# A change to a kernel

A Trainium2 kernel in raw Bass. Each change is traced through the code before it is run; then its result is given, and at the end why.

## The kernel

This version passes the check below.

~~~python
from contextlib import ExitStack
import concourse.bass as bass
from concourse import mybir
F32 = mybir.dt.float32
I32 = mybir.dt.int32
U8 = mybir.dt.uint8
ALU = mybir.AluOpType
ACT = mybir.ActivationFunctionType
P = 128
FIELDS = 32
QUADS = P // FIELDS
BATCH = 512
DIM = 256
CHUNKS = DIM // P
GROUPS = BATCH // QUADS
SLOTS = FIELDS // QUADS
H1 = 512
H2 = 256
N1 = H1 // P
N2 = H2 // P
DENSE = 16
ROW_BYTES = DIM * 4
BLOCK = 128
BLOCKS = BATCH // BLOCK
BLOCK_GROUPS = BLOCK // QUADS
HOTS = (0, 4, 4, 4)
HOT = max(HOTS)
HOT_CHUNKS = 8
HOT_BATCH = BATCH - BLOCK
UNIT = tuple((l, b) for b in range(BLOCKS - 1) for l in range(HOT - HOTS[b + 1], HOT))
UNITS = len(UNIT)
UNIT_STEPS = HOT_CHUNKS * CHUNKS
MASKS = 3
COLD = tuple(FIELDS - hot for hot in HOTS)
OWN = tuple(QUADS * cold for cold in COLD)
BLOCK_FETCHES = tuple(BLOCK_GROUPS - hot for hot in HOTS)
FIRST_FETCH = tuple(sum(BLOCK_FETCHES[:b]) for b in range(BLOCKS))
FETCHES = sum(BLOCK_FETCHES)
PAIRS = FETCHES // 2
RING = 24
PARTS = tuple((BLOCK_GROUPS * b + first, BLOCK_GROUPS * b + end) for b in range(BLOCKS)
              for first, end in (((0, 16), (16, 32)) if b < BLOCKS - 1 else
                                 ((0, 8), (8, 16), (16, 24), (24, 32))))
SET = 32
SETS = BLOCK // SET
FIRST_SET = len(PARTS) - SETS
HALF = FIELDS // 2
FOURS = HALF // QUADS
PACKED = FOURS + 1
MOVED = ((2, 11, 20, 0), (1, 7, 24, 1), (0, 3, 28, 2))
MOVED_ALONE = HALF - 1
MOVES = len(MOVED) + FOURS
SINGLE = (43, 83, 109)
SP_ROWS = 320
ACT_ROWS = P * len(SINGLE) - SP_ROWS
ACT_ROW_PAIRS = range(10, 42)
LOAD = 32
GATHERED = tuple(n for n in range(FETCHES) if n not in SINGLE)
FIRST_IDLE_PASSES = 26
IDLE_PASSES = 6
SET_AT = {52: 0, 54: 1}
def block_of(fetch):
    return max(b for b in range(BLOCKS) if fetch >= FIRST_FETCH[b])
def group_of(fetch):
    b = block_of(fetch)
    return BLOCK_GROUPS * b + fetch - FIRST_FETCH[b]
def groups_by(pair):
    fetch = 2 * pair + 2
    return group_of(fetch) if fetch < FETCHES else GROUPS
def last_pair(b):
    return (FIRST_FETCH[b] + BLOCK_FETCHES[b]) // 2 - 1
def dots_by_pair():
    at = {}
    for part, (_, end) in enumerate(PARTS[:-2]):
        ready = next(pair for pair in range(PAIRS) if groups_by(pair) >= end)
        if part >= FIRST_SET:
            first, pieces = ready + 1, ((0, 4), (4, 8))
        elif end == BLOCK_GROUPS * (BLOCKS - 1):
            first, pieces = ready + 2, ((0, 4), (4, 8))
        else:
            first, pieces = ready + 2, ((0, 2), (2, 4), (4, 6), (6, 8))
        for i, piece in enumerate(pieces):
            at.setdefault(first + i, []).append((part, piece))
    return at
DOTS_AT = dots_by_pair()
MOVE_AT = {22: 0, 36: 1, 47: 2}
def mlp_stages():
    at = {}
    for n in range(2 * N1):
        at.setdefault(24 + n, []).append(("h1", 0, n // 2, n % 2, 2))
    for m in range(N2):
        at.setdefault(33 + m, []).append(("h2", 0, m))
    at.setdefault(36, []).append(("y", 0))
    for n in range(N1):
        at.setdefault(38 + n, []).append(("h1", 1, n // 2, n % 2, 2))
    for m in range(2, N1):
        at.setdefault(41 + m, []).append(("h1", 1, m, 0, 1))
    for m in range(N2):
        at.setdefault(46, []).append(("h2", 1, m))
    at.setdefault(48, []).append(("y", 1))
    for m in range(N1):
        at.setdefault(48 + m, []).append(("h1", 2, m, 0, 1))
    for m in range(N2):
        at.setdefault(53, []).append(("h2", 2, m))
    at.setdefault(55, []).append(("y", 2))
    return at
MLP_AT = mlp_stages()
def lookups_by_pair():
    at = {}
    pair = 1
    for unit in range(UNITS):
        first = 0
        for steps in (5, 5, 6) if unit in (0, 1, 2, 7, 8, 9) else (4, 4, 4, 4):
            at[pair] = (unit, first, first + steps)
            first += steps
            pair += 1
    return at
LOOKUP_AT = lookups_by_pair()
UNIT_END = {unit: pair for pair, (unit, _, end) in LOOKUP_AT.items() if end == UNIT_STEPS}
FIRST_USE = {l: min(n for n, (table, _) in enumerate(UNIT) if table == l) for l, _ in UNIT}
UNIT_START = {unit: pair for pair, (unit, first, _) in LOOKUP_AT.items() if first == 0}
LOAD_AT = {1: ("table", 1, 0), 2: ("table", 1, 1), 4: ("table", 2, 0), 5: ("table", 2, 1), 6: ("ids", 1),
           7: ("table", 3, 0), 8: ("table", 3, 1), 9: ("ids", 2),
           **{10 + n: ("w1_packed", n) for n in range(PACKED)}, 16: ("w2",),
           **{24 + n: ("w1", n) for n in range(SLOTS)}}
def tower_kernel(nc, ids, single_ids, hot_ids, hot_tables, tables, dense, w1, w1_packed, w2, vectors, y):
    with ExitStack() as ctx:
        def sb(name, shape, dt=F32):
            return ctx.enter_context(nc.sbuf_tensor(name, shape, dt))
        def psum(name, shape):
            return ctx.enter_context(nc.psum_tensor(name, shape, F32))
        def sem(name):
            return ctx.enter_context(nc.semaphore(name))
        ids_sb = sb("ids_sb", [P, 2, FETCHES], I32)
        idx = sb("idx", [P, FETCHES], I32)
        ident = sb("ident", [P, P])
        rows = sb("rows", [P, RING, DIM])
        single_sb = sb("single_sb", [1, 2, SP_ROWS + ACT_ROWS], I32)
        row_at = sb("row_at", [1, SP_ROWS + ACT_ROWS], I32)
        single_rows = sb("single_rows", [P, len(SINGLE), DIM])
        hot_ids_sb = sb("hot_ids_sb", [P, BLOCKS - 1, HOT, BLOCK], I32)
        hot_number_i = sb("hot_number_i", [P, HOT_CHUNKS], I32)
        hot_number = sb("hot_number", [P, HOT_CHUNKS])
        hot_sb = sb("hot_sb", [P, HOT, HOT_CHUNKS, DIM])
        mask = sb("mask", [P, MASKS, HOT_CHUNKS, BLOCK])
        hot_xt = sb("hot_xt", [P, CHUNKS, HOT_BATCH, HOT])
        xt = sb("xt", [P, 2, CHUNKS, 2, QUADS, FIELDS])
        last_xt = sb("last_xt", [P, BLOCKS - 1, CHUNKS, HOT, QUADS, FIELDS])
        z = sb("z", [P, SLOTS, BATCH])
        z_alone = sb("z_alone", [P, BATCH - BLOCK])
        w1_sb = sb("w1_sb", [P, SLOTS, H1])
        w1_packed_sb = sb("w1_packed_sb", [P, PACKED, H1])
        w2_sb = sb("w2_sb", [P, N1, H2])
        vec_sb = sb("vec_sb", [P, N1 + 2 * N2])
        h1 = sb("h1", [P, N1, BLOCK])
        sums = sb("sums", [P, SETS, H1])
        adder = sb("adder", [P, SET])
        h2 = sb("h2", [P, N2, BLOCK])
        y_row = sb("y_row", [1, BATCH])
        single_u8 = single_rows[:].bitcast(U8)
        tables_u8 = tables.rearrange("r d -> (r d)").bitcast(U8)
        b1 = vec_sb[:, 0:N1]
        b2 = vec_sb[:, N1:N1 + N2]
        w3 = vec_sb[:, N1 + N2:N1 + 2 * N2]
        xt_ps = psum("xt_ps", [P, 2, CHUNKS, 2, P])
        gram_ps = psum("gram_ps", [P, 3, 16, FIELDS])
        hot_ps = psum("hot_ps", [P, 4, BLOCK])
        act_ps = psum("act_ps", [P, 4, BLOCK])
        dve_ps = psum("dve_ps", [P, 4, BLOCK])
        h1_ps = [act_ps[:, 0, :], dve_ps[:, 0, :], act_ps[:, 1, :], dve_ps[:, 1, :]]
        h2_ps = [act_ps[:, 2, :], dve_ps[:, 2, :]]
        y_ps = dve_ps[0:1, 3, :]
        hot_bank = hot_ps[:].rearrange("p a b -> p (a b)")
        last_banks = [gram_ps[:, n].rearrange("p a b -> p (a b)")[:, 0:H1 // 2]
                      for n in ((len(PARTS) - 2) % 3, (len(PARTS) - 3) % 3)]
        ids_loaded = sem("ids_loaded")
        single_loaded = sem("single_loaded")
        hot_ids_loaded = [sem(f"hot_ids_loaded_{n}") for n in range(BLOCKS - 1)]
        hot_loaded = [[sem(f"hot_loaded_{l}_{n}") for n in range(2)] for l in range(HOT)]
        dense_loaded = sem("dense_loaded")
        w1_loaded = sem("w1_loaded")
        w1_packed_loaded = sem("w1_packed_loaded")
        z_zeroed = sem("z_zeroed")
        dense_alone_loaded = sem("dense_alone_loaded")
        moved = [sem(f"moved_{b}") for b in range(BLOCKS - 1)]
        w2_loaded = sem("w2_loaded")
        vec_loaded = sem("vec_loaded")
        idx_ready = sem("idx_ready")
        row_summed = sem("row_summed")
        row_at_ready = sem("row_at_ready")
        ident_zeroed = sem("ident_zeroed")
        ident_ready = sem("ident_ready")
        numbered = sem("numbered")
        number_ready = sem("number_ready")
        mask_ready = sem("mask_ready")
        looked_up = sem("looked_up")
        hot_copied = sem("hot_copied")
        rows_landed = [sem(f"rows_landed_{n}") for n in range(RING)]
        single_landed = [sem(f"single_landed_{n}") for n in range(len(SINGLE))]
        transposed = sem("transposed")
        xt_ready = sem("xt_ready")
        xt_last_dve = sem("xt_last_dve")
        xt_last_act = sem("xt_last_act")
        hot_placed = sem("hot_placed")
        hot_placed_last = sem("hot_placed_last")
        gram_done = sem("gram_done")
        adder_ready = sem("adder_ready")
        set_done = sem("set_done")
        set_copied = sem("set_copied")
        last_set_done = sem("last_set_done")
        last_set_act = sem("last_set_act")
        last_set_dve = sem("last_set_dve")
        z_dve = sem("z_dve")
        z_act = sem("z_act")
        h1_done = sem("h1_done")
        h1_act = sem("h1_act")
        h1_dve = sem("h1_dve")
        h2_done = sem("h2_done")
        h2_act = sem("h2_act")
        h2_dve = sem("h2_dve")
        y_done = sem("y_done")
        y_copied = sem("y_copied")
        y_stored = sem("y_stored")
        z_by_quad = z[:].rearrange("p s (g q) -> p q g s", q=QUADS)
        def copy_dots(copy, quads, part, piece):
            first, end = PARTS[part]
            for q, jq in [(q, jq) for q in quads for jq in range(QUADS)][piece[0]:piece[1]]:
                if first < BLOCK_GROUPS * (BLOCKS - 1):
                    last = copy(
                        z_by_quad[FIELDS * jq:FIELDS * (jq + 1), q, first:end, :].rearrange(
                            "p g (h s) -> p g h s", s=FOURS),
                        gram_ps[FIELDS * q:FIELDS * (q + 1), part % 3, 0:end - first, :].rearrange(
                            "p g (h j s) -> p j g h s", j=QUADS, s=FOURS)[:, jq])
                    continue
                lo = 1 if jq == 0 else 0
                last = copy(
                    z_by_quad[FIELDS * jq:FIELDS * (jq + 1), q, first:end, lo:SLOTS],
                    gram_ps[FIELDS * q:FIELDS * (q + 1), part % 3, 0:end - first, SLOTS * jq + lo:SLOTS * (jq + 1)])
            return last
        def copy_own(copy, pair, places):
            bank = pair % 2
            if block_of(2 * pair) == 0:
                return copy(xt[:, bank, :, places].rearrange("p k l q f -> p (k l q f)"),
                            xt_ps[:, bank, :, places].rearrange("p k l r -> p (k l r)"))
            b = block_of(2 * pair)
            return copy(xt[:, bank, :, places].rearrange("p k l q f -> p (k l) q f")[:, :, :, 0:COLD[b]],
                        xt_ps[:, bank, :, places, 0:OWN[b]].rearrange("p k l (q f) -> p (k l) q f", q=QUADS))
        def copy_shared(copy, fetch, ps, chunks, count):
            b = block_of(fetch)
            field = fetch - FIRST_FETCH[b]
            to = last_xt[:, b - 1, chunks, 0:HOTS[b]].rearrange("p k g q f -> p k (g q) f")
            return copy(to[:, :, :, field:field + count].rearrange("p k s f -> p k f s"), ps)
        def place_hot(copy, pair):
            s = QUADS * group_of(2 * pair) - BLOCK
            b = block_of(2 * pair)
            return copy(xt[:, pair % 2].rearrange("p k l q f -> p k (l q) f")[:, :, :, COLD[b]:FIELDS],
                        hot_xt[:, :, s:s + 2 * QUADS, HOT - HOTS[b]:HOT])
        def place_hot_last(copy, b):
            s = BLOCK * b - QUADS * HOTS[b]
            return copy(last_xt[:, b - 1, :, 0:HOTS[b]].rearrange("p k g q f -> p k (g q) f")[:, :, :, COLD[b]:FIELDS],
                        hot_xt[:, :, s:s + QUADS * HOTS[b], HOT - HOTS[b]:HOT])
        def fetch_rows(engine, kind, lo, hi):
            _, starts = nc.values_load_multi_w_load_instructions(
                row_at[:, lo:hi], engines=[kind], min_val=0, max_val=(tables.shape[0] - 1) * ROW_BYTES,
                skip_runtime_bounds_check_because="each DMA checks its own address against the table's end")
            for n, start in enumerate(starts):
                at, p = divmod(lo + n, P)
                yield engine.dma_start(single_u8[p:p + 1, at, :], tables_u8[bass.ds(start, ROW_BYTES)]
                                       ).then_inc(single_landed[at], 16)
        block = ctx.enter_context(nc.Block())
        @block.sync
        def _(sp):
            sp.dma_start(ids_sb[:], ids).then_inc(ids_loaded, 16)
            sp.dma_start(single_sb[:], single_ids).then_inc(single_loaded, 16)
            sp.wait_ge(row_at_ready, 1)
            for lo in range(0, SP_ROWS, LOAD):
                for _ in fetch_rows(sp, mybir.EngineType.SP, lo, min(lo + LOAD, SP_ROWS)):
                    pass
            sp.wait_ge(y_copied, BLOCKS)
            sp.dma_start(y.rearrange("b o -> o b"), y_row[:]).then_inc(y_stored, 16)
            sp.wait_ge(y_stored, 16)
        @block.gpsimd
        def _(pool):
            nc.gpsimd.iota(hot_number_i[:], pattern=[[1, HOT_CHUNKS]], base=0,
                           channel_multiplier=HOT_CHUNKS).then_inc(numbered, 1)
            nc.gpsimd.memset(ident[:], 0.0).then_inc(ident_zeroed, 1)
            pool.wait_ge(ident_zeroed, 1)
            nc.gpsimd.affine_select(out=ident[:], in_=ident[:], compare_op=ALU.not_equal, fill=1.0,
                                    base=0, pattern=[[-1, P]], channel_multiplier=1).then_inc(ident_ready, 1)
            pool.wait_ge(idx_ready, 1)
            for n, fetch in enumerate(GATHERED):
                if n == RING:
                    pool.wait_ge(idx_ready, 2)
                if n >= RING:
                    pool.wait_ge(transposed, GATHERED[n - RING] + 1)
                pool.indirect_dma_start(rows[:, n % RING, :], None, tables,
                                        bass.IndirectOffsetOnAxis(idx[:, fetch:fetch + 1], 0)
                                        ).then_inc(rows_landed[n % RING], 16)
        @block.tensor
        def _(pe):
            def fetched(fetch):
                if fetch in SINGLE:
                    n = SINGLE.index(fetch)
                    pe.wait_ge(single_landed[n], 16 * P)
                    return single_rows[:, n, :]
                n = GATHERED.index(fetch)
                pe.wait_ge(rows_landed[n % RING], 16 * (n // RING + 1))
                return rows[:, n % RING, :]
            def transpose_fetch(fetch):
                x = fetched(fetch)
                for k in range(CHUNKS):
                    last = nc.tensor.transpose(xt_ps[:, fetch // 2 % 2, k, fetch % 2, :], x[:, P * k:P * (k + 1)],
                                               ident[:])
                last.then_inc(transposed, 1)
            def gram_group(g, group_xt):
                part = max(n for n in range(len(PARTS)) if g >= PARTS[n][0])
                at = g - PARTS[part][0]
                if at == 0 and part >= 3:
                    pe.wait_ge(z_dve, part - 2)
                    pe.wait_ge(z_act, part - 2)
                for k in range(CHUNKS):
                    for q in range(QUADS):
                        x = group_xt[:, k, q, :]
                        last = nc.tensor.matmul(gram_ps[FIELDS * q:FIELDS * (q + 1), part % 3, at, :],
                                                x, x, start=(k == 0), stop=(k == CHUNKS - 1))
                last.then_inc(gram_done, 1)
            def gram_fetch(fetch):
                gram_group(group_of(fetch), xt[:, fetch // 2 % 2, :, fetch % 2])
            def gram_last(b):
                pe.wait_ge(hot_placed_last, b)
                for n in range(HOTS[b]):
                    gram_group(BLOCK_GROUPS * (b + 1) - HOTS[b] + n, last_xt[:, b - 1, :, n])
            def wait_placed(pair):
                if block_of(2 * pair) > 0:
                    pe.wait_ge(hot_placed, pair - last_pair(0))
            def gram_pair(pair):
                pe.wait_ge(xt_ready, pair + 1)
                wait_placed(pair)
                for place in range(2):
                    gram_fetch(2 * pair + place)
                b = block_of(2 * pair)
                if b and pair == last_pair(b):
                    gram_last(b)
            def look_up(unit, first, end):
                l, b = UNIT[unit]
                for step in range(first, end):
                    k, c = divmod(step, HOT_CHUNKS)
                    if step == 0:
                        pe.wait_ge(mask_ready, unit + 1)
                        if unit:
                            pe.wait_ge(hot_copied, unit)
                    if unit == FIRST_USE[l] and k == 0 and c % (HOT_CHUNKS // 2) == 0:
                        pe.wait_ge(hot_loaded[l][2 * c // HOT_CHUNKS], 16)
                    last = nc.tensor.matmul(hot_ps[:, k, :], hot_sb[:, l, c, P * k:P * (k + 1)],
                                            mask[:, unit % MASKS, c, :],
                                            start=(c == 0), stop=(c == HOT_CHUNKS - 1))
                if end == UNIT_STEPS:
                    last.then_inc(looked_up, 1)
            def idle(passes):
                for _ in range(passes):
                    nc.tensor.transpose(hot_ps[:, 0, :], ident[:], ident[:])
            def h1_part(b, m, n, count):
                if n == 0:
                    if m == 0 and b:
                        pe.wait_ge(h2_act, b)
                    elif m == 1 and b:
                        pe.wait_ge(y_copied, b)
                    elif m >= 2:
                        pe.wait_ge(h1_dve if m % 2 else h1_act, 2 * b + 1)
                if n == 0 and m == 0:
                    parts = sum(end <= BLOCK_GROUPS * (b + 1) for _, end in PARTS)
                    pe.wait_ge(z_dve, parts)
                    pe.wait_ge(z_act, parts)
                    if b == 0:
                        pe.wait_ge(dense_alone_loaded, 16)
                        pe.wait_ge(w1_packed_loaded, 16 * PACKED)
                    pe.wait_ge(moved[b], 16 * MOVES)
                middle = PACKED - PACKED // count
                for s in range(middle * n, PACKED if n == count - 1 else middle):
                    samples = slice(BLOCK * b, BLOCK * (b + 1))
                    last = nc.tensor.matmul(h1_ps[m], w1_packed_sb[:, s, P * m:P * (m + 1)],
                                            z[:, FOURS + s, samples] if s < FOURS else z_alone[:, samples],
                                            start=(s == 0), stop=(s == PACKED - 1))
                if n == count - 1:
                    last.then_inc(h1_done, 1)
            def multiply_set(n, ps, features):
                if n == 0:
                    pe.wait_ge(dense_loaded, 16)
                    pe.wait_ge(w1_loaded, 16 * SLOTS)
                pe.wait_ge(z_dve, FIRST_SET + n + 1)
                pe.wait_ge(z_act, FIRST_SET + n + 1)
                first = BLOCK * (BLOCKS - 1) + SET * n
                for s in range(SLOTS):
                    q = s % QUADS
                    last = nc.tensor.matmul(ps[SET * q:SET * (q + 1), :], z[:, s, first:first + SET],
                                            w1_sb[:, s, features], start=(s < QUADS), stop=(s >= QUADS))
                return last
            def first_sets(n):
                if n:
                    pe.wait_ge(set_copied, n)
                multiply_set(n, hot_bank, slice(0, H1)).then_inc(set_done, 1)
            def add_set(n, m):
                return nc.tensor.matmul(h1_ps[m][:, SET * n:SET * (n + 1)], sums[:, n, P * m:P * (m + 1)], adder[:])
            def add_first_set(n):
                pe.wait_ge(h2_act, BLOCKS - 1)
                pe.wait_ge(y_copied, BLOCKS - 1)
                pe.wait_ge(adder_ready, 1)
                pe.wait_ge(set_copied, n + 1)
                for m in range(N1):
                    add_set(n, m)
            def h2_part(b, m):
                if b == 0:
                    pe.wait_ge(w2_loaded, 16)
                pe.wait_ge(h1_act, 2 * b + 2)
                for k in (0, 2, 1, 3):
                    if m == 0 and k % 2:
                        pe.wait_ge(h1_dve, 2 * b + k // 2 + 1)
                    last = nc.tensor.matmul(h2_ps[m], w2_sb[:, k, P * m:P * (m + 1)],
                                            h1[:, k, :], start=(k == 0), stop=(k == N1 - 1))
                last.then_inc(h2_done, 1)
            def y_all(b):
                if b == 0:
                    pe.wait_ge(vec_loaded, 16)
                pe.wait_ge(h2_dve, b + 1)
                for m in reversed(range(N2)):
                    if m == 0:
                        pe.wait_ge(h2_act, b + 1)
                    last = nc.tensor.matmul(y_ps, w3[:, m:m + 1], h2[:, m, :],
                                            start=(m == N2 - 1), stop=(m == 0))
                last.then_inc(y_done, 1)
            def mlp_at(pair):
                for kind, *what in MLP_AT.get(pair, ()):
                    if kind == "h1":
                        h1_part(*what)
                    elif kind == "h2":
                        h2_part(*what)
                    else:
                        y_all(*what)
            pe.wait_ge(ident_ready, 1)
            idle(FIRST_IDLE_PASSES)
            for place in range(2):
                transpose_fetch(place)
            for pair in range(1, PAIRS - 1):
                for place in range(2):
                    transpose_fetch(2 * pair + place)
                gram_pair(pair - 1)
                if pair in LOOKUP_AT:
                    look_up(*LOOKUP_AT[pair])
                mlp_at(pair)
                if pair in SET_AT:
                    first_sets(SET_AT[pair])
            gram_pair(PAIRS - 2)
            for n in range(len(SET_AT)):
                add_first_set(n)
            transpose_fetch(FETCHES - 2)
            pe.wait_ge(xt_ready, PAIRS)
            wait_placed(PAIRS - 1)
            gram_fetch(FETCHES - 2)
            idle(IDLE_PASSES)
            x = fetched(FETCHES - 1)
            for k in range(CHUNKS):
                last = nc.tensor.transpose(xt_ps[:, k, 0, 0, :], x[:, P * k:P * (k + 1)], ident[:])
            last.then_inc(transposed, 1)
            idle(IDLE_PASSES)
            pe.wait_ge(xt_last_dve, 1)
            pe.wait_ge(xt_last_act, 1)
            gram_fetch(FETCHES - 1)
            gram_last(BLOCKS - 1)
            first_sets(SETS - 2)
            for n, ps in enumerate(last_banks):
                multiply_set(SETS - 1, ps, slice(H1 // 2 * n, H1 // 2 * (n + 1))).then_inc(last_set_done, 1)
            add_first_set(SETS - 2)
            pe.wait_ge(last_set_dve, 1)
            add_set(SETS - 1, 0)
            pe.wait_ge(last_set_act, 1)
            add_set(SETS - 1, 2).then_inc(h1_done, 2)
            add_set(SETS - 1, 1)
            add_set(SETS - 1, 3).then_inc(h1_done, 2)
            b = BLOCKS - 1
            for m in range(N2):
                h2_part(b, m)
            y_all(b)
        def last_own(copy, k):
            return copy(xt[:, (PAIRS - 1) % 2, k, 1, :, 0:COLD[-1]],
                        xt_ps[:, k, 0, 0, 0:OWN[-1]].rearrange("p (q f) -> p q f", q=QUADS))
        def last_shared(copy, k):
            return copy_shared(copy, FETCHES - 1, xt_ps[:, k, 0:1, 0:1, OWN[-1]:P], slice(k, k + 1), 1)
        @block.vector
        def _(dve):
            dve.wait_ge(ids_loaded, 16)
            for lo, hi in ((0, RING + 1), (RING + 1, FETCHES)):
                nc.vector.tensor_tensor(idx[:, lo:hi], ids_sb[:, 0, lo:hi], ids_sb[:, 1, lo:hi],
                                        ALU.add).then_inc(idx_ready, 1)
            dve.wait_ge(single_loaded, 16)
            nc.vector.tensor_tensor(row_at[:], single_sb[:, 0, :], single_sb[:, 1, :],
                                    ALU.add).then_inc(row_summed, 1)
            dve.wait_ge(row_summed, 1)
            nc.vector.tensor_scalar(row_at[:], row_at[:], ROW_BYTES, None, ALU.mult).then_inc(row_at_ready, 1)
            nc.vector.memset(z_alone[:], 0.0).then_inc(z_zeroed, 1)
            dve.wait_ge(numbered, 1)
            nc.vector.tensor_copy(hot_number[:], hot_number_i[:]).then_inc(number_ready, 1)
            def make_mask(unit):
                l, b = UNIT[unit]
                if unit == 0:
                    dve.wait_ge(number_ready, 1)
                if unit == 0 or b != UNIT[unit - 1][1]:
                    dve.wait_ge(hot_ids_loaded[b], 16)
                if unit >= MASKS:
                    dve.wait_ge(looked_up, unit - MASKS + 1)
                for c in range(HOT_CHUNKS):
                    last = nc.vector.tensor_scalar(mask[:, unit % MASKS, c, :],
                                                   hot_ids_sb[:, b, l, :],
                                                   hot_number[:, c:c + 1], None, ALU.is_equal)
                last.then_inc(mask_ready, 1)
            def copy_pair(pair):
                dve.wait_ge(transposed, 2 * pair + 2)
                if block_of(2 * pair):
                    copy_shared(nc.vector.tensor_copy, 2 * pair, xt_ps[:, pair % 2, :, :, OWN[block_of(2 * pair)]:P],
                                slice(0, CHUNKS), 2)
                copy_own(nc.vector.tensor_copy, pair, slice(0, 2)).then_inc(xt_ready, 1)
            def dots(part, piece):
                dve.wait_ge(gram_done, PARTS[part][1])
                last = copy_dots(nc.vector.tensor_copy, (0, 1), part, piece)
                if piece[1] == 8:
                    last.then_inc(z_dve, 1)
            def h1_relu(b, m):
                dve.wait_ge(h1_done, N1 * b + m + 1)
                nc.vector.tensor_scalar(h1[:, m, :], h1_ps[m], b1[:, m:m + 1], 0.0,
                                        ALU.add, ALU.max).then_inc(h1_dve, 1)
            def h2_relu(b):
                dve.wait_ge(h2_done, N2 * b + 2)
                nc.vector.tensor_scalar(h2[:, 1, :], h2_ps[1], b2[:, 1:2], 0.0,
                                        ALU.add, ALU.max).then_inc(h2_dve, 1)
            def y_copy(b):
                dve.wait_ge(y_done, b + 1)
                nc.vector.tensor_copy(y_row[:, BLOCK * b:BLOCK * (b + 1)], y_ps).then_inc(y_copied, 1)
            def mlp_behind(pair):
                for kind, b, *what in MLP_AT.get(pair - 1, ()):
                    if kind == "h1" and what[0] % 2 and what[1] == what[2] - 1:
                        h1_relu(b, what[0])
                    elif kind == "h2" and what[0] == 1:
                        h2_relu(b)
                    elif kind == "y":
                        y_copy(b)
            for pair in range(PAIRS - 1):
                copy_pair(pair)
                if pair == 2:
                    dve.wait_ge(vec_loaded, 16)
                if pair == 0:
                    make_mask(0)
                    make_mask(1)
                for unit in range(2, UNITS):
                    if pair == UNIT_START[unit] - 2:
                        make_mask(unit)
                for part, piece in DOTS_AT.get(pair, ()):
                    dots(part, piece)
                mlp_behind(pair)
                if pair == UNIT_END[UNITS - 1]:
                    dve.wait_ge(ident_ready, 1)
                    for q in range(QUADS):
                        here = slice(SET * q, SET * (q + 1))
                        last = nc.vector.tensor_copy(adder[here, :], ident[here, here])
                    last.then_inc(adder_ready, 1)
            part = len(PARTS) - 1
            dots(part - 1, (0, 4))
            dve.wait_ge(transposed, FETCHES - 1)
            copy_shared(nc.vector.tensor_copy, FETCHES - 2, xt_ps[:, (PAIRS - 1) % 2, :, 0:1, OWN[-1]:P],
                        slice(0, CHUNKS), 1)
            copy_own(nc.vector.tensor_copy, PAIRS - 1, slice(0, 1)).then_inc(xt_ready, 1)
            dots(part - 1, (4, 8))
            dve.wait_ge(transposed, FETCHES)
            last_own(nc.vector.tensor_copy, 0)
            last_shared(nc.vector.tensor_copy, 0).then_inc(xt_last_dve, 1)
            dots(part, (0, 8))
            dve.wait_ge(last_set_done, 1)
            nc.vector.tensor_copy(sums[:, SETS - 1, 0:H1 // 2], last_banks[0]).then_inc(last_set_dve, 1)
            b = BLOCKS - 1
            dve.wait_ge(h1_done, N1 * BLOCKS)
            h1_relu(b, 1)
            h1_relu(b, 3)
            h2_relu(b)
            y_copy(b)
        @block.scalar
        def _(act):
            hot_by_row = hot_tables.rearrange("l (p c) d -> l p c d", c=HOT_CHUNKS)
            def load_table(l, n):
                half = slice(n * HOT_CHUNKS // 2, (n + 1) * HOT_CHUNKS // 2)
                act.dma_start(hot_sb[:, l, half, :], hot_by_row[l, :, half, :]).then_inc(hot_loaded[l][n], 16)
            def load_ids(b):
                act.dma_start(hot_ids_sb[:, b].rearrange("p l n -> p (l n)"),
                              hot_ids[b:b + 1, :].to_broadcast([P, HOT * BLOCK])
                              ).then_inc(hot_ids_loaded[b], 16)
            act.wait_ge(ids_loaded, 16)
            load_ids(0)
            act.wait_ge(rows_landed[0], 16)
            load_table(UNIT[0][0], 0)
            load_table(UNIT[0][0], 1)
            act.dma_start(vec_sb[:], vectors).then_inc(vec_loaded, 16)
            act.wait_ge(z_zeroed, 1)
            act.dma_start(z_alone[HALF:FIELDS, :], dense[0:DENSE, 0:BATCH - BLOCK]).then_inc(dense_alone_loaded, 16)
            act.dma_start(z[0:FIELDS, 0, BATCH - BLOCK:BATCH], dense[:, BATCH - BLOCK:BATCH]
                          ).then_inc(dense_loaded, 16)
            def move_dots(b):
                parts = sum(end <= BLOCK_GROUPS * (b + 1) for _, end in PARTS)
                act.wait_ge(z_dve, parts)
                act.wait_ge(z_act, parts)
                if b == 0:
                    act.wait_ge(z_zeroed, 1)
                samples = slice(BLOCK * b, BLOCK * (b + 1))
                for quad, rows_of, free, to in MOVED:
                    act.dma_start(z[FIELDS * to + free:FIELDS * to + free + rows_of, FOURS:SLOTS, samples],
                                  z[FIELDS * quad:FIELDS * quad + rows_of, 0:FOURS, samples]).then_inc(moved[b], 16)
                quad = QUADS - 1
                for s in range(FOURS):
                    act.dma_start(z_alone[FIELDS * s:FIELDS * s + MOVED_ALONE, samples],
                                  z[FIELDS * quad:FIELDS * quad + MOVED_ALONE, s, samples]).then_inc(moved[b], 16)
            def load_at(pair):
                if pair in LOAD_AT:
                    kind, *what = LOAD_AT[pair]
                    act.wait_ge(transposed, 2 * pair)
                    if kind == "table":
                        load_table(*what)
                    elif kind == "ids":
                        load_ids(*what)
                    elif kind == "w1_packed":
                        act.dma_start(w1_packed_sb[:, what[0], :], w1_packed[:, what[0], :]
                                      ).then_inc(w1_packed_loaded, 16)
                    elif kind == "w1":
                        act.dma_start(w1_sb[:, what[0], :], w1[:, what[0], :]).then_inc(w1_loaded, 16)
                    else:
                        act.dma_start(w2_sb[:], w2.rearrange("(k p) n -> p k n", p=P)).then_inc(w2_loaded, 16)
            def all_rows():
                for lo in range(SP_ROWS, SP_ROWS + ACT_ROWS, LOAD):
                    yield from fetch_rows(act, mybir.EngineType.Activation, lo,
                                          min(lo + LOAD, SP_ROWS + ACT_ROWS))
            rows_left = all_rows()
            def some_rows(pair):
                if pair in ACT_ROW_PAIRS:
                    if pair == ACT_ROW_PAIRS[0]:
                        act.wait_ge(row_at_ready, 1)
                    for _ in range(ACT_ROWS // len(ACT_ROW_PAIRS)):
                        next(rows_left)
            def copy_looked_up(unit):
                l, b = UNIT[unit]
                act.wait_ge(looked_up, unit + 1)
                nc.scalar.copy(hot_xt[:, :, BLOCK * b:BLOCK * (b + 1), l], hot_ps[:, 0:CHUNKS, :]
                               ).then_inc(hot_copied, 1)
            def copy_set(n):
                act.wait_ge(set_done, n + 1)
                nc.scalar.copy(sums[:, n, :], hot_bank).then_inc(set_copied, 1)
            def place(pair):
                if block_of(2 * pair):
                    act.wait_ge(hot_copied, sum(HOTS[:block_of(2 * pair) + 1]))
                    act.wait_ge(gram_done, groups_by(pair - 2))
                    place_hot(nc.scalar.copy, pair).then_inc(hot_placed, 1)
                    b = block_of(2 * pair)
                    if 2 * pair == FIRST_FETCH[b]:
                        place_hot_last(nc.scalar.copy, b).then_inc(hot_placed_last, 1)
            def dots(part, piece):
                act.wait_ge(gram_done, PARTS[part][1])
                last = copy_dots(nc.scalar.copy, (2, 3), part, piece)
                if piece[1] == 8:
                    last.then_inc(z_act, 1)
            def h1_relu(b, m, wait=True):
                if wait:
                    act.wait_ge(h1_done, N1 * b + m + 1)
                nc.scalar.activation(h1[:, m, :], h1_ps[m], ACT.Relu, bias=b1[:, m:m + 1]).then_inc(h1_act, 1)
            def h2_relu(b):
                act.wait_ge(h2_done, N2 * b + 1)
                nc.scalar.activation(h2[:, 0, :], h2_ps[0], ACT.Relu, bias=b2[:, 0:1]).then_inc(h2_act, 1)
            def mlp_behind(pair):
                for kind, b, *what in MLP_AT.get(pair - 1, ()):
                    if kind == "h1" and what[0] % 2 == 0 and what[1] == what[2] - 1:
                        h1_relu(b, what[0])
                    elif kind == "h2" and what[0] == 0:
                        h2_relu(b)
            for pair in range(PAIRS - 1):
                load_at(pair)
                if pair in MOVE_AT:
                    move_dots(MOVE_AT[pair])
                for unit in range(UNITS):
                    if UNIT_END[unit] == pair - 1:
                        copy_looked_up(unit)
                place(pair + 1)
                if pair == 2:
                    act.wait_ge(vec_loaded, 16)
                for part, piece in DOTS_AT.get(pair, ()):
                    dots(part, piece)
                mlp_behind(pair)
                if pair - 1 in SET_AT:
                    copy_set(SET_AT[pair - 1])
                some_rows(pair)
            part = len(PARTS) - 1
            dots(part - 1, (0, 8))
            act.wait_ge(transposed, FETCHES)
            last_own(nc.scalar.copy, 1)
            last_shared(nc.scalar.copy, 1).then_inc(xt_last_act, 1)
            dots(part, (0, 8))
            copy_set(SETS - 2)
            act.wait_ge(last_set_done, 2)
            nc.scalar.copy(sums[:, SETS - 1, H1 // 2:H1], last_banks[1]).then_inc(last_set_act, 1)
            b = BLOCKS - 1
            act.wait_ge(h1_done, N1 * b + N1 // 2)
            h1_relu(b, 0, False)
            h1_relu(b, 2, False)
            h2_relu(b)
def interaction_weights(w_top1, order):
    import numpy as np
    out = np.zeros((QUADS, FIELDS, SLOTS, w_top1.shape[1]), w_top1.dtype)
    number = np.zeros((FIELDS, FIELDS), np.int64)
    i, j = np.triu_indices(FIELDS, k=1)
    number[i, j] = number[j, i] = np.arange(len(i))
    out[j // SLOTS, i, j % SLOTS] = w_top1[number[order[i], order[j]]]
    out[0, :DENSE, 0] = w_top1[len(i):]
    return out.reshape(P, SLOTS, -1)
def packed_weights(w_top1, order):
    import numpy as np
    out = np.zeros((QUADS, FIELDS, PACKED, w_top1.shape[1]), w_top1.dtype)
    number = np.zeros((FIELDS, FIELDS), np.int64)
    i, j = np.triu_indices(FIELDS, k=1)
    number[i, j] = number[j, i] = np.arange(len(i))
    free = {quad: (to, first) for quad, _, first, to in MOVED}
    for a, b in zip(i, j):
        h, quad, s = b // HALF, b % HALF // FOURS, b % FOURS
        if h:
            at = (quad, a, s)
        elif quad in free:
            at = (free[quad][0], free[quad][1] + a, s)
        else:
            at = (s, a, FOURS)
        out[at] = w_top1[number[order[a], order[b]]]
    out[0, HALF:, FOURS] = w_top1[len(i):]
    return out.reshape(P, PACKED, -1)
def kernel(**inputs):
    import numpy as np
    import concourse.bacc as bacc
    from concourse.bass_utils import run_bass_kernel_spmd
    a = {name: np.asarray(x) for name, x in inputs.items()}
    tables = [a[f"tbl_{f}"] for f in range(FIELDS)]
    starts = np.cumsum([0] + [len(t) for t in tables[:-1]]).astype(np.int32)
    by_size = sorted(range(FIELDS), key=lambda f: len(tables[f]))
    order = np.array(sorted(by_size[HOT:]) + by_size[:HOT])
    sample = np.zeros((P, FETCHES), np.int64)
    field = np.zeros((P, FETCHES), np.int64)
    for fetch in range(FETCHES):
        b = block_of(fetch)
        width, own = COLD[b], OWN[b]
        sample[:own, fetch] = QUADS * group_of(fetch) + np.arange(own) // width
        field[:own, fetch] = order[np.arange(own) % width]
        sample[own:, fetch] = BLOCK * (b + 1) - (P - own) + np.arange(P - own)
        field[own:, fetch] = order[fetch - FIRST_FETCH[b]] if b else 0
    ids = np.stack([a["ids"][sample, field], starts[field]], axis=1)
    dense = np.zeros((FIELDS, BATCH), a["dense_ctx"].dtype)
    dense[:DENSE] = a["dense_ctx"].T
    arrays = {
        "ids": np.ascontiguousarray(ids),
        "single_ids": np.ascontiguousarray(ids[:, :, list(SINGLE)].transpose(1, 2, 0).reshape(1, 2, -1)),
        "hot_ids": np.ascontiguousarray(
            a["ids"][BLOCK:, order[FIELDS - HOT:]].reshape(BLOCKS - 1, BLOCK, HOT).transpose(0, 2, 1).reshape(BLOCKS - 1, -1)),
        "hot_tables": np.stack([np.concatenate([tables[f], np.zeros((P * HOT_CHUNKS - len(tables[f]), DIM),
                                                                    tables[f].dtype)]) for f in order[FIELDS - HOT:]]),
        "tables": np.concatenate(tables, axis=0),
        "dense": dense,
        "w1": interaction_weights(a["W_top1"], order),
        "w1_packed": packed_weights(a["W_top1"], order),
        "w2": np.ascontiguousarray(a["W_top2"]),
        "vectors": np.ascontiguousarray(np.concatenate(
            [a[n].reshape(-1, P) for n in ("b_top1", "b_top2", "W_top3")], axis=0).T),
    }
    nc = bacc.Bacc("TRN2", target_bir_lowering=False, num_devices=1)
    args = [nc.dram_tensor(name, x.shape, mybir.dt.from_np(x.dtype), kind="ExternalInput").ap()
            for name, x in arrays.items()]
    y = nc.dram_tensor("y", (BATCH, 1), F32, kind="ExternalOutput").ap()
    tower_kernel(nc, *args, y)
    run = run_bass_kernel_spmd(nc, [arrays], core_ids=[0])
    return run.results[0]["y"]
~~~

## The check

Each version is built for the chip and then run in the instruction-level simulator with its race detector on. The run must end, and the outputs must be finite and agree with the reference within bounds. A version can fail by a data race, a semaphore race, a deadlock, NaN or inf, wrong values, a read of memory that it has not written, or a refusal by the build. The simulator fills memory that was never written with NaN and refuses most reads of bytes that still belong to an earlier tile. The race detector takes semaphore waits and drains, with what follows from them, as order. Queue order serves between TensorE's matmuls and transposes, except in the row-tile case below; on another engine it does not order a compute instruction's write after an earlier compute instruction's read, whatever the distance. It also counts as data races, when nothing orders them, two engines on one PSUM bank and 32-partition quadrant, reads included; two matmuls from different row tiles of one tiling mode into one bank and quadrant; and two Pool instructions in which different Q7 cores both read or both write the same 16 partitions, the cores being counted from each operand's start partition. A wait on an engine's compute instruction covers its earlier compute instructions. Most reads of SBUF or PSUM bytes last written under another tensor's name are refused, padding included.

## Change 1, to the kernel above

~~~diff
--- before.py
+++ after.py
@@ -23,7 +23,7 @@
 BLOCK = 128
 BLOCKS = BATCH // BLOCK
 BLOCK_GROUPS = BLOCK // QUADS
-HOTS = (0, 4, 4, 4)
+HOTS = (0, 4, 6, 4)
 HOT = max(HOTS)
 HOT_CHUNKS = 8
 HOT_BATCH = BATCH - BLOCK
@@ -58,7 +58,7 @@
 GATHERED = tuple(n for n in range(FETCHES) if n not in SINGLE)
 FIRST_IDLE_PASSES = 26
 IDLE_PASSES = 6
-SET_AT = {52: 0, 54: 1}
+SET_AT = {52: 0, 53: 1}
 def block_of(fetch):
     return max(b for b in range(BLOCKS) if fetch >= FIRST_FETCH[b])
 def group_of(fetch):
@@ -83,17 +83,15 @@
             at.setdefault(first + i, []).append((part, piece))
     return at
 DOTS_AT = dots_by_pair()
-MOVE_AT = {22: 0, 36: 1, 47: 2}
+MOVE_AT = {22: 0, 36: 1, 46: 2}
 def mlp_stages():
     at = {}
     for n in range(2 * N1):
-        at.setdefault(24 + n, []).append(("h1", 0, n // 2, n % 2, 2))
+        at.setdefault(29 + n, []).append(("h1", 0, n // 2, n % 2, 2))
     for m in range(N2):
-        at.setdefault(33 + m, []).append(("h2", 0, m))
-    at.setdefault(36, []).append(("y", 0))
-    for n in range(N1):
-        at.setdefault(38 + n, []).append(("h1", 1, n // 2, n % 2, 2))
-    for m in range(2, N1):
+        at.setdefault(38 + m, []).append(("h2", 0, m))
+    at.setdefault(41, []).append(("y", 0))
+    for m in range(N1):
         at.setdefault(41 + m, []).append(("h1", 1, m, 0, 1))
     for m in range(N2):
         at.setdefault(46, []).append(("h2", 1, m))
@@ -102,7 +100,7 @@
         at.setdefault(48 + m, []).append(("h1", 2, m, 0, 1))
     for m in range(N2):
         at.setdefault(53, []).append(("h2", 2, m))
-    at.setdefault(55, []).append(("y", 2))
+    at.setdefault(54, []).append(("y", 2))
     return at
 MLP_AT = mlp_stages()
 def lookups_by_pair():
@@ -110,7 +108,7 @@
     pair = 1
     for unit in range(UNITS):
         first = 0
-        for steps in (5, 5, 6) if unit in (0, 1, 2, 7, 8, 9) else (4, 4, 4, 4):
+        for steps in (5, 5, 6) if unit in (0, 1, 2, 4, 6, 8, 10, 11, 12) else (8, 8) if unit in (5, 7, 9) else (4, 4, 4, 4):
             at[pair] = (unit, first, first + steps)
             first += steps
             pair += 1
@@ -119,8 +117,9 @@
 UNIT_END = {unit: pair for pair, (unit, _, end) in LOOKUP_AT.items() if end == UNIT_STEPS}
 FIRST_USE = {l: min(n for n, (table, _) in enumerate(UNIT) if table == l) for l, _ in UNIT}
 UNIT_START = {unit: pair for pair, (unit, first, _) in LOOKUP_AT.items() if first == 0}
-LOAD_AT = {1: ("table", 1, 0), 2: ("table", 1, 1), 4: ("table", 2, 0), 5: ("table", 2, 1), 6: ("ids", 1),
-           7: ("table", 3, 0), 8: ("table", 3, 1), 9: ("ids", 2),
+LOAD_AT = {1: ("table", 3, 0), 2: ("table", 3, 1), 4: ("table", 4, 0), 5: ("table", 4, 1), 6: ("ids", 1),
+           7: ("table", 5, 0), 8: ("table", 5, 1), 9: ("ids", 2),
+           15: ("table", 0, 0), 17: ("table", 0, 1), 18: ("table", 1, 0), 19: ("table", 1, 1),
            **{10 + n: ("w1_packed", n) for n in range(PACKED)}, 16: ("w2",),
            **{24 + n: ("w1", n) for n in range(SLOTS)}}
 def tower_kernel(nc, ids, single_ids, hot_ids, hot_tables, tables, dense, w1, w1_packed, w2, vectors, y):
~~~

### Trace

1. The diff, hunk by hunk.
   - `HOTS` becomes (0, 4, 6, 4). This changes `HOT`, `UNIT`, `COLD`, `OWN`, the fetch counts, and the shapes of `hot_sb`, `hot_ids_sb`, `hot_xt`, `last_xt`, `ids_sb` and `idx`, plus the `hot_loaded` list.
   - `SET_AT` moves set 1 to pair 53, touching `hot_ps`, `set_done` and `set_copied`.
   - `MOVE_AT` moves block 2 to pair 46 (`moved`).
   - `mlp_stages` shifts the block 0 and 1 stages and moves y 2 to pair 54.
   - `lookups_by_pair` has new step splits, touching `hot_ps`, `mask_ready` and `looked_up`.
   - `LOAD_AT` renumbers the tables and adds tables 0 and 1 at pairs 15, 17, 18 and 19 (`hot_sb`, `hot_loaded`).

2. Derived constants.
   - `HOT` = 6, `COLD` = (32, 28, 26, 28), `OWN` = (128, 112, 104, 112).
   - `BLOCK_FETCHES` = (32, 28, 26, 28), `FIRST_FETCH` = (0, 32, 60, 86), `FETCHES` = 114, `PAIRS` = 57.
   - Every block has an even number of fetches, so no pair straddles two blocks.
   - For block 2, 26 own groups cover 104 samples and `P - own` = 24 rows cover the last six groups. The 26 fetches give those samples their 26 cold fields, which is consistent.
   - `SINGLE` = (43, 83, 109) stays below 114.

3. Does SBUF still hold it? Bytes per partition:
   - ids_sb 912, idx 456, ident 512, rows 24576, single_sb 3072, row_at 1536, single_rows 3072: running total 34136.
   - hot_ids_sb 9216, both number buffers 64, hot_sb 49152, mask 12288, hot_xt 18432: 123288.
   - xt 4096, last_xt 18432, z 16384, z_alone 1536: 163736.
   - w1_sb 16384, w1_packed_sb 10240, w2_sb 4096, vec_sb 32: 194488.
   - h1 2048, sums 8192, adder 128, h2 1024, y_row 2048: 207928.
   - The Trainium skill's SBUF page gives about 208 KiB usable. About 4,900 bytes remain, and padding of a few small buffers does not use that up. It fits. PSUM shapes are unchanged.

4. Are the new operands legal?
   - `copy_own` for block 2 splits 104 columns as q=4, f=26.
   - `place_hot` writes 26:32 from `hot_xt[..., 0:6]`, six fields each side.
   - For blocks 1 and 3 it writes 28:32 from l = 2..5, and `UNIT` produces those l.
   - `hot_tables` needs the six smallest tables to have at most 1024 rows. The table sizes are in `setup_inputs`, which is not printed, so this stays open.

5. Unit numbering. `UNIT` takes l from `range(HOT - HOTS[b + 1], HOT)`.
   - b=0 gives l 2..5, units 0 to 3. b=1 gives l 0..5, units 4 to 9. b=2 gives l 2..5, units 10 to 13.
   - `FIRST_USE` is 2→0, 3→1, 4→2, 5→3, 0→4, 1→5.

6. Lookup schedule.
   - Units 0, 1 and 2 take pairs 1-3, 4-6 and 7-9.
   - Unit 3 takes four pairs, 10-13.
   - Unit 4 is in the (5, 5, 6) list, so it takes pairs 14, 15 and 16 with steps 0-4, 5-9 and 10-15.
   - Unit 5 takes 17-18 with (8, 8). The last, unit 13, takes 38-41.

7. Are the masks made in time? From unit 2 on, `make_mask` runs at `UNIT_START[unit] - 2`.
   - Unit 4 is made at DVE pair 12 and waits `looked_up` ≥ 2, met at PE pair 6.
   - Unit 8 is made at pair 22 and waits for unit 5, which ends at 18.
   - Unit 13 is made at 36 and waits for unit 10, which ends at 31. No cycle here.

8. Are tables 2 to 5 loaded in time?
   - Table 2 is loaded before the ACT loop.
   - Table 3 loads at pairs 1 and 2 for unit 1 at pair 4, table 4 at 4 and 5 for unit 2 at 7, and table 5 at 7 and 8 for unit 3 at 10.
   - Each `act.wait_ge(transposed, 2 * pair)` is below what PE reached before its lookup. These close.
   - The later dict entries have keys 10 to 14, 16 and 24 to 31, so none overwrites 15, 17, 18 or 19.

9. Table 0, used by unit 4 at PE iteration 14.
   - PE transposes fetches 28 and 29 first, so `transposed` reaches 30. It then runs `gram_pair(13)`, then `look_up(4, 0, 5)`.
   - Step 0 has k=0, c=0. It waits `mask_ready` ≥ 5, and `hot_copied` ≥ 4.
   - Unit 3 ended at PE pair 13, and ACT copies it at its pair 14 on `looked_up` ≥ 4. That is met.
   - Step 0 then waits `hot_loaded[0][0]`. ACT issues that load in `load_at(15)` after `transposed` ≥ 30, which already holds.
   - Can ACT leave its pair 14? Its w1_packed load needs 28, `place(15)` is in block 0 and does nothing, and part 0's dots ended at pair 12. Single rows need only `row_at_ready`. So the first half loads and steps 0 to 3 can run.

10. Step 4 belongs to the same call, because the first split is 5 steps.
    - There k=0, c=4. The condition `unit == FIRST_USE[l] and k == 0 and c % (HOT_CHUNKS // 2) == 0` is true.
    - The index `2 * c // HOT_CHUNKS` is 1, so PE waits `hot_loaded[0][1]` ≥ 16 while still in iteration 14.
    - The only issuer of that increment is `load_table(0, 1)` in `load_at(17)`. It stands behind `act.wait_ge(transposed, 34)`.
    - Even `load_at(16)` for w2 needs `transposed` ≥ 32.

11. Can anything else raise `transposed` past 30?
    - Its increments come only from `last.then_inc(transposed, 1)` on PE transposes. Fetches 30 to 33 are transposed in iterations 15 and 16, after the blocked wait in PE's in-order stream.
    - No other engine increments `hot_loaded[0][1]`, and table 0 is not preloaded, since `UNIT[0][0]` is 2.
    - PE waits for ACT's DMA and ACT waits for PE's transposes. The cycle is closed on every schedule.

12. The same pattern sits at table 1. Unit 5 starts at pair 17 with steps 0 to 7 and needs the half loaded at `load_at(19)`, which waits for 38 while PE has produced 36. It would block too, but it comes later.

13. Remaining places, briefly. The shifted MLP stages, `MOVE_AT` and `SET_AT` all act at pair 22 or later, beyond the stop at 14. Before pair 14 the lookups reuse `hot_ps` only behind `hot_copied`, and the mask slots are guarded by `looked_up`. No race appears earlier.

14. Weighing. The table row counts are an unseen risk, and SBUF fits by the sum above. The certain fault is PE at unit 4, step 4, waiting for a load that ACT places behind transposes PE has not reached. The forecast is a deadlock in the simulator.

Verdict before the run: it deadlocks (chance of passing: 2 in 100).

### Result

The version deadlocked.

~~~text
DeadlockException: Deadlock detected!
simulate(): machine quiescent with 54 timeline(s) still parked — deadlock:
  core 0 I-1026: parked on SemWait { wait: SyncWait { sync_type: semaphore, id: 186, ant_name: Some("y_copied"), wait_mode: sem_ge_imm, wait_value: Some(4), wait_reg: None }, receive_overhead_ns: 0 }
  core 0 I-1232: parked on SemWait { wait: SyncWait { sync_type: semaphore, id: 164, ant_name: Some("transposed"), wait_mode: sem_ge_imm, wait_value: Some(31), wait_reg: None }, receive_overhead_ns: 8 }
  core 0 I-1902: parked on SemWait { wait: SyncWait { sync_type: semaphore, id: 106, ant_name: Some("hot_loaded_0_1"), wait_mode: sem_ge_imm, wait_value: Some(16), wait_reg: None }, receive_overhead_ns: 29 }
[cut]
~~~

## Trying a fix

Steps 10 and 11 found it: `hot_loaded_0_1` ≥ 16 is PE's wait at unit 4, step 4. `transposed` ≥ 31 is Pool's, behind fetch 30. The cut hides ACT's wait. Step 12's table 1 needs the same cure: earlier keys, with `w1_packed` moved off them.

~~~diff
--- before.py
+++ after.py
@@ -120,6 +120,6 @@
 LOAD_AT = {1: ("table", 3, 0), 2: ("table", 3, 1), 4: ("table", 4, 0), 5: ("table", 4, 1), 6: ("ids", 1),
            7: ("table", 5, 0), 8: ("table", 5, 1), 9: ("ids", 2),
-           15: ("table", 0, 0), 17: ("table", 0, 1), 18: ("table", 1, 0), 19: ("table", 1, 1),
-           **{10 + n: ("w1_packed", n) for n in range(PACKED)}, 16: ("w2",),
+           10: ("table", 0, 0), 11: ("table", 0, 1), 12: ("table", 1, 0), 13: ("table", 1, 1),
+           **{17 + n: ("w1_packed", n) for n in range(PACKED)}, 16: ("w2",),
            **{24 + n: ("w1", n) for n in range(SLOTS)}}
 def tower_kernel(nc, ids, single_ids, hot_ids, hot_tables, tables, dense, w1, w1_packed, w2, vectors, y):
~~~

Tables 0 and 1 now load at pairs 10 to 13, needing `transposed` at most 26, before units 4 and 5 at pairs 14 and 17. The packed weights take keys 17 to 21, overwrite nothing, and precede their first use at pair 29. Buffers and counts stay. The build and `hot_tables` already got through. The recounted MLP, move and set waits close; a hidden race in those shifted stages is the remaining risk. Chance of passing: 90 in 100.

The patched version passed the check.

The pass confirms that loading tables 0 and 1 at pairs 10 to 13 clears the deadlock and that nothing behind it fails; the patched version was not run on a chip. Both tables were mended in one patch, so the table 1 half is not proven alone. No wait is added, and all of change 1 stays except the pairs of its four load slots for tables 0 and 1. The `w1_packed` loads give up pairs 10 to 14 for 17 to 21, still ahead of pair 29.

## Why change 1 failed

The rule comes from the code: a load must not be issued behind PE work that follows PE's own wait for it. In the passing kernel the same waits stood, but every table was first used in units 0 to 3 and loaded at pair 8 or earlier. A chip would hang too, since both waits are in the program; not run.

The trace in hindsight. The forecast was right, for the right cause; steps 9 to 11 decided it. Steps 10 and 11 name only the `transposed` waits and pass over a nearer one: `place(16)` at ACT pair 15 waits for `gram_done` ≥ `groups_by(14)` = 30 where PE has finished 28 groups, so ACT never reaches `load_at(16)`. The cycle is the same. Recounted and correct: 114 fetches, 207928 bytes, unit 4 at pairs 14 to 16. Step 4 left the table sizes open on the unprinted `setup_inputs`; the patched version keeps `HOT` at 6, so its pass settles them for the simulator, and whether SBUF holds the buffers of step 3 with them. Step 12's second cycle was never reached by the failing run; the patched version lacks it, because both halves of table 1 are issued by pair 13.

To carry over. When a change renumbers lookup units or tables, compute each table's first-use pair. Half by half, compare the semaphore counts needed by the load's own wait, and by every wait before it in ACT's program order, with what PE has produced at the exact step that waits for that half.
